# A change to a kernel

A Trainium2 kernel in raw Bass. Each change is traced through the code before it is run; then its result is given, and at the end why.

## The inputs

The reference program's inputs, by name, type and shape:

~~~text
x: float32 [32, 112, 256]
ctx_1024: float32 [32, 375, 256]
mask_BxS2_bk1: bool [32, 375]
L0_attn_q_a: float32 [16, 256, 64]
L0_attn_q_b: float32 [16, 64, 16]
L0_attn_k_a: float32 [16, 256, 64]
L0_attn_k_b: float32 [16, 64, 16]
L0_attn_v_w: float32 [256, 256]
L0_attn_v_b: float32 [256]
L0_attn_o_w: float32 [256, 256]
L0_attn_o_b: float32 [256]
L0_xattn_Wq: float32 [256, 512]
L0_xattn_Wkv: float32 [256, 1024]
L0_xattn_Wo: float32 [512, 256]
L0_xattn_ln_x_g: float32 [256]
L0_xattn_ln_x_b: float32 [256]
L0_xattn_ln_l_g: float32 [256]
L0_xattn_ln_l_b: float32 [256]
L0_xattn_ln_o_g: float32 [256]
L0_xattn_ln_o_b: float32 [256]
L0_ffn_router_w: float32 [256, 8]
L0_ffn_router_b: float32 [8]
L0_ffn_W1: float32 [8, 256, 128]
L0_ffn_b1: float32 [8, 128]
L0_ffn_W2: float32 [8, 128, 256]
L0_ffn_b2: float32 [8, 256]
L1_attn_W_DQ: float32 [256, 64]
L1_attn_W_UQ: float32 [64, 256]
L1_attn_W_QR: float32 [64, 128]
L1_attn_W_DKV: float32 [256, 64]
L1_attn_W_UK: float32 [64, 256]
L1_attn_W_UV: float32 [64, 256]
L1_attn_W_KR: float32 [256, 8]
L1_attn_W_O: float32 [256, 256]
L1_xattn_Wq: float32 [256, 256]
L1_xattn_Wk: float32 [256, 256]
L1_xattn_Wv: float32 [256, 256]
L1_xattn_Wo: float32 [256, 256]
L1_xattn_bo: float32 [256]
L1_ffn_wq: float32 [256, 256]
L1_ffn_wk: float32 [256, 256]
L1_ffn_wv: float32 [256, 256]
L1_ffn_wp: float32 [256, 256]
L1_ffn_wo: float32 [256, 256]
L1_ffn_ln1_g: float32 [256]
L1_ffn_ln1_b: float32 [256]
L1_ffn_ln2_g: float32 [256]
L1_ffn_ln2_b: float32 [256]
L1_ffn_sel_w: float32 [256, 32]
L1_ffn_keys: float32 [32, 256, 128]
L1_ffn_values: float32 [32, 128, 256]
~~~

## The kernel

This version passes the check below. Parts that the changes do not touch are left out, as marked.

~~~python
from contextlib import ExitStack
import numpy as np
import concourse.bass as bass
from concourse import mybir
F32 = mybir.dt.float32
U8 = mybir.dt.uint8
ACT = mybir.ActivationFunctionType
ALU = mybir.AluOpType
AX_X = mybir.AxisListType.X
P = 128
T = 112
D = 256
DC = D // P
H = 16
HD = D // H
SLOT = 32
HS = P // SLOT
HG = H // HS
S2 = 375
CC = 3
CK = S2 // CC
KQ = S2 + T
XH, XD = 8, 64
# ... lines 24 to 44 left out
REGION = TOKENS
# ... lines 46 to 112 left out
def bc(ap, axis, n):
    v = ap.unsqueeze(axis)
    shape = list(v.shape)
    shape[axis] = n
    return v.to_broadcast(shape)
class Chain:
    def __init__(self, eng, sem, once=None):
        self.eng, self.sem, self.once = eng, sem, once
# ... lines 121 to 142 left out
def over(eng, n, body, chain=None):
# ... lines 144 to 160 left out
def at_least(eng, sem, n):
    if not isinstance(n, int) or n > 0:
        eng.wait_ge(sem, n)
# ... lines 164 to 185 left out
def decoder(nc, t):
    NB = t["x"].shape[0]
    whole = ExitStack()
    with whole:
        def allocators(stack, tag):
            def sb(name, shape, dt=F32):
                return stack.enter_context(nc.sbuf_tensor(f"{tag}_{name}", shape, dt))
            def psum(name, shape=(P, 512)):
                return stack.enter_context(nc.psum_tensor(f"{tag}_{name}", list(shape), F32))
            sems = []
            def release():
                if sems:
                    nc.clear_and_free_semaphores(sems)
                    nc.all_engine_barrier()
            stack.callback(release)
            def sem(name):
                sems.append(nc.alloc_semaphore(f"{tag}_{name}"))
                return sems[-1]
            return sb, psum, sem
        sb, _, _ = allocators(whole, "g")
        X = sb("residual", [P, NB, D])
        C = sb("constants", [P, CONST_W])
        half = sb("minus_half", [P, 4])
        def const(name, parts=P):
            at, width = CONST[name]
            return C[0:parts, at:at + width]
        G = dict(NB=NB, X=X, constants=C, const=const, half=half, alloc=allocators, t=t)
        with ExitStack() as layer1:
            sb, _, sem = allocators(layer1, "d1")
            G["empty"], G["emptied"] = sb("empty", [P, D + 2]), sem("emptied")
            G["slots"] = nc.dram_tensor("expert_slots", [E1 * REGION + P, D + 2], F32).ap()
            G["replies"] = nc.dram_tensor("expert_replies", [TOKENS * K1 + P * TILES, D], F32).ap()
            G["slots0"] = nc.dram_tensor("first_slots", [E0 * REGION + P, D + 2], F32).ap()
            G["replies0"] = nc.dram_tensor("first_replies", [TOKENS * K0 + P * TILES0, D], F32).ap()
            G["emptied0"] = sem("emptied0")
            W1, ahead = layer1_weights(nc, G, layer1)
            with ExitStack() as ffn:
                M = first_weights(nc, G, ffn, W1)
                G["tables"] = dict(zero=[], loaded=sem("tables_loaded"))
                with ExitStack() as layer0:
                    W = load_layer0(nc, G, layer0, [M["everything"], ahead])
                    G["first"] = FirstDispatch(nc, G, layer0, M, W, W1)
# ... lines 228 to 235 stand in the diff
            routed_experts(nc, G, layer1, W1)
def rows_in_slots(w):
    return w.rearrange("(g a d) n -> a d g n", g=HG, a=HS)
def load_layer0(nc, G, stack, background):
    t, NB = G["t"], G["NB"]
    sb, _, sem = G["alloc"](stack, "w0")
    W = dict(wq=sb("wq", [P, DC, D]), wk=sb("wk", [P, DC, D]), wv=sb("wv", [P, DC, D]),
             wo=sb("wo", [P, DC, D]), vb=sb("vb", [P, DC]), ob=sb("ob", [P, D]),
             xq=sb("xq", [P, DC, 512]), xkv=sb("xkv", [P, DC, 1024]), xo=sb("xo", [P, 4, D]),
             lnx=sb("lnx", [P, 2, DC]), lnl=sb("lnl", [P, 2, DC]), lno=sb("lno", [P, 2, D]),
             ctx=[sb(f"ctx{i}", [P, CC, D]) for i in range(2)], mask=[sb(f"mask{i}", [P, S2], U8) for i in range(2)],
             ctx_loaded=[sem(f"ctx_loaded{i}") for i in range(2)], mask_loaded=[sem(f"mask_loaded{i}") for i in range(2)])
# ... lines 248 to 251 left out
    cross += [(W["lno"][:, i, :], t[f"L0_xattn_ln_o_{gb}"].partition_broadcast(P)) for i, gb in enumerate("gb")]
# ... lines 253 to 260 left out
    with ExitStack() as own:
        sbt, psum, sem = G["alloc"](own, "p0")
# ... lines 263 to 335 left out
def frames(eng, NB, body, chain=None, ahead=AHEAD, behind=BEHIND, turns=2, unroll=None):
# ... lines 337 to 354 left out
def attention(nc, G, stack, cfg):
    NB, const = G["NB"], G["const"]
    plan = cfg.plan
    U = plan.units
    sb, psum, sem = G["alloc"](stack, cfg.tag)
# ... lines 360 to 503 left out
        self.ahead, self.behind, self.turns, self.unroll = ahead, behind, turns, unroll
# ... lines 505 to 509 left out
class Timetable(Flow):
    def __init__(self, banks, steps, bankless, NB, turns, behind, grouped, until):
        super().__init__(banks, steps, bankless, ahead=NB, behind=behind, turns=turns)
        self.grouped, self.until, self.NB = grouped, until, NB
        self.spots = {}
        for e in range(NB + behind):
            for name in self.order:
                if self.due(name, e - self.age[name]):
                    self.spots[name, e - self.age[name]] = len(self.spots)
        self.n = -(-len(self.spots) // banks) * banks
    def due(self, name, b):
        if name in self.grouped and b % 4 != 3:
            return False
        return 0 <= b < self.until.get(name, self.NB)
    def spot_of(self, name, b):
        return self.spots[name, b], 0
def stream(nc, G, stack, cfg):
    NB, plan = G["NB"], cfg.plan
    sb, psum, sem = G["alloc"](stack, cfg.tag)
# ... lines 529 to 573 left out
        self.stats, self.mv = sb(f"stats{tag}", [P, 6]), sb(f"mv{tag}", [P, 2])
        self.var, self.rstd = sb(f"var{tag}", [P, 1]), sb(f"rstd{tag}", [P, 1])
        self.var_ready, self.rstd_ready = sem(f"var_ready{tag}"), sem(f"rstd_ready{tag}")
class Phase:
    pairs = False
    bounds = True
    scale = 1.0
# ... lines 581 to 583 left out
        self.nc, self.G, self.W = nc, G, W
        self.X, self.const = G["X"], G["const"]
        self.NB = G["NB"]
# ... lines 587 to 596 left out
    def allocate_norm(self, sb, sem, tag=""):
# ... lines 598 to 645 left out
    def ready(self, eng, name, b, claimed=None):
# ... lines 647 to 649 left out
    def ready_all(self, eng, names, b, claimed=None):
# ... lines 651 to 663 left out
        for _, name in last.values():
# ... lines 665 to 698 left out
class FirstDispatch:
# ... lines 700 to 702 left out
    PE = ("gT0", "gT1", "route", "rank")
# ... lines 704 to 706 left out
    def __init__(self, nc, G, stack, M, W, W1):
        self.nc, self.G, self.M = nc, G, M
        sb, _, _ = G["alloc"](stack, "d0")
        Q, E, K, NB = self.Q, E0, K0, G["NB"]
# ... lines 711 to 716 left out
        self.score, self.more, self.equal, self.run, self.again, self.taken, self.restart = (quarter("rv", 8 + i) for i in range(7))
# ... lines 718 to 721 left out
        self.stats = flat["ro"][:, 288:312].rearrange("p (q s) -> p q s", q=Q)
# ... lines 723 to 757 left out
    def pool(self, pool, name, b):
        gp = self.nc.gpsimd
        if name == "gpow":
            pool.wait_ge(self.var_ready, b // 4 + 1)
            gp.tensor_tensor(self.rstd[0:T, :], self.var[0:T, :], self.G["half"][0:T, 0:self.Q], ALU.pow).then_inc(self.rstd_ready, 1)
# ... lines 763 to 791 left out
                    ins = nc.tensor.matmul(bank[0:T, i * E:(i + 1) * E], self.xT[f][:, i * T:(i + 1) * T], self.M["route"][:, f, :],
                                           start=(f == 0), stop=(f == DC - 1))
# ... lines 794 to 813 left out
    def dve(self, dve, name, b, c, chain):
        nc, ring, phase, Q, E, K = self.nc, self.phase.ring, self.phase, self.Q, E0, K0
        X, g = self.G["X"], b // Q
        score, more, equal, run, again, taken = self.score, self.more, self.equal, self.run, self.again, self.taken
# ... lines 818 to 820 left out
        if name == "gstats":
            nc.vector.bn_stats(self.stats[0:T, b % Q, :], X[0:T, b, :]).then_inc(self.measured, 1)
# ... lines 823 to 846 left out
        elif name == "choose1":
# ... lines 848 to 860 left out
            chain.link(nc.vector.scalar_tensor_tensor(line(again), line(run), float(K), line(equal), ALU.is_le, ALU.mult))
            chain.link(nc.vector.tensor_tensor(more[0:T, :, :], more[0:T, :, :], again[0:T, :, :], ALU.add))
# ... lines 863 to 873 left out
        elif name == "choose2":
            c, _ = phase.plan.spot_of("rank", b)
# ... lines 876 to 880 left out
        elif name == "choose3":
# ... lines 882 to 889 left out
        elif name == "tag":
            self.landed(dve, b)
            dve.wait_ge(self.matched, g + 1)
            to = self.room(b)
            nc.vector.tensor_scalar(to[:, :, D], self.part("reply0", T)[:, 0:K], float(b * T * K), None, ALU.add)
            nc.vector.tensor_reduce(to[:, :, D + 1], self.match[0:T, b % Q, :, :], AX_X, ALU.add).then_inc(self.tagged, 1)
class LatentAttention(Phase):
    tag = "x0"
    scale = XD ** -0.5 * XD ** -0.5
# ... lines 899 to 911 stand in the diff
                              NB=self.NB, turns=2, behind=10, grouped=FirstDispatch.GROUPED, until=FirstDispatch.UNTIL)
    def allocate(self, sb, sem):
        self.norm, self.norm2 = self.allocate_norm(sb, sem), self.allocate_norm(sb, sem, "2")
        self.out_norm = self.allocate_norm(sb, sem, "3")
        self.cstats, self.cmv = sb("cstats", [P, CC, 6]), sb("cmv", [P, CC, 2])
        self.cvar, self.crstd = sb("cvar", [P, CC]), sb("crstd", [P, CC])
        self.cvar_ready, self.crstd_ready = sem("cvar_ready"), sem("crstd_ready")
        self.ctx, self.ctx_loaded = self.W["ctx"], self.W["ctx_loaded"]
        self.mask, self.mask_loaded = self.W["mask"], self.W["mask_loaded"]
        self.keep = sb("keep", [P, XK])
        self.xn, self.ctx_n = self.dispatch.spare, sb("ctx_n", [P, CC, D])
# ... lines 923 to 935 left out
        self.mask_used, self.set_up = sem("mask_used"), sem("set_up")
# ... lines 937 to 946 left out
    def pool_start(self, pool, chain):
        pool.memset(self.minus_one[:, :], -1.0).then_inc(self.power_ready, 1)
        pool.wait_ge(self.power_ready, 1)
        pool.memset(self.keep[:, S2:XK - 1], BIG).then_inc(self.set_up, 1)
        pool.memset(self.keep[:, XK - 1:XK], -BIG).then_inc(self.set_up, 1)
        pool.memset(self.kv[:, :, XK - 1:XK], 0.0).then_inc(self.set_up, 1)
# ... lines 953 to 1105 left out
    def act_start(self, act):
        self.arrived(act)
        act.wait_ge(self.set_up, 3)
        act.dma_start(self.G["slots"][E1 * REGION:E1 * REGION + P, :], self.G["empty"][:, :]).then_inc(self.G["emptied"], 16)
    def dve_start(self, dve, chain):
        self.arrived(dve)
        dve.wait_ge(self.set_up, 3)
    def dve(self, dve, name, b, par, c, body, chain):
        nc, ring, X = self.nc, self.ring, self.X
        ctx = self.ctx[par]
        if name in FirstDispatch.DVE:
            self.dispatch.dve(dve, name, b, c, chain)
        elif name == "stats":
            self.norm_stats(self.norm, X[0:T, b, :], chain)
            dve.wait_ge(self.ctx_loaded[par], loads(b, par))
# ... lines 1121 to 1171 left out
        elif name == "finish":
            project, at = self.plan.spot_of("project", b)
# ... lines 1174 to 1183 left out
def load_context(W, G, sp, batches, before_reuse=None):
    def load(b, par, before=None):
        if before is not None:
            before_reuse(before)
        sp.dma_start(W["ctx"][par][0:CK, :, :],
                     G["t"]["ctx_1024"][b].rearrange("(c p) d -> p c d", p=CK)).then_inc(W["ctx_loaded"][par], 16)
        sp.dma_start(W["mask"][par][0:T, :], G["t"]["mask"][b].partition_broadcast(T)).then_inc(W["mask_loaded"][par], 16)
# ... lines 1191 to 1280 left out
class CausalAttention(Streamed):
    tag = "a0"
    scale = HD ** -0.5
    def __init__(self, nc, G, W):
        super().__init__(nc, G, W)
        self.plan = Flow(4, [("stats", 0), ("scores", 2), ("f0", 3), ("k", 1), ("bound", 2), ("f1", 3), ("f2", 3), ("scale", 0),
                             ("top", 2), ("f3", 3), ("bias", 0), ("less", 2), ("onT", 4), ("q", 1), ("heads", 3), ("xT", 0),
                             ("v", 1), ("exp", 2), ("back", 3), ("project", 4)],
                         bankless=("stats", "scale", "bias", "scores", "bound", "top", "less", "exp"))
    def allocate(self, sb, sem):
# ... lines 1291 to 1300 left out
        self.xn_ready, self.set_up, self.x_biased = sem("xn_ready"), sem("set_up"), sem("x_biased")
        self.scored, self.bounded, self.topped = sem("scored"), sem("bounded"), sem("topped")
        self.lessened, self.exped = sem("lessened"), sem("exped")
    def sync(self, sp):
# ... lines 1305 to 1311 left out
        slots, empty = self.G["slots0"], self.G["empty"]
# ... lines 1313 to 1315 left out
        sp.dma_start(slots[E0 * REGION:E0 * REGION + P, :], empty[:, :]).then_inc(self.G["emptied0"], 16)
# ... lines 1317 to 1356 left out
    def act(self, act, name, b, par, c, body):
# ... lines 1358 to 1360 left out
        elif name == "q":
            bank = ring.take(act, c, body)
            for p in range(2):
                ins = nc.scalar.activation(self.q[par][:, p, :, :].rearrange("p f t -> p (f t)"), bank[:, 0:DC * T], ACT.Copy,
                                           scale=self.const("parity")[:, p:p + 1])
# ... lines 1366 to 1368 left out
        elif name == "v":
            if isinstance(b, int) and b == 0:
                act.wait_ge(self.set_up, 2)
            self.copy_out(act, c, body, self.v[par][0:T, :, 0:HD],
                          lambda bank: bank[0:T, 0:D].rearrange("t (h d) -> t h d", h=H))
        elif name == "exp":
            act.wait_ge(self.lessened, b + 1)
            self.reuse(act, "f3", b)
            nc.scalar.activation(self.probs[0:T, :, :], self.held[0:T, :, :], ACT.Exp, scale=self.scale).then_inc(self.exped, 1)
# ... lines 1378 to 1390 left out
    def dve(self, dve, name, b, par, c, body, chain):
# ... lines 1392 to 1396 left out
        elif name == "scale":
            self.reuse(dve, "xT", b)
            self.norm_scale(dve, self.norm, b, self.xn[0:T, :], X[0:T, b, :]).then_inc(self.xn_ready, 1)
            if isinstance(b, int) and b == 0:
                for i in range(2):
                    nc.vector.memset(self.v[i][:], 1.0).then_inc(self.set_up, 1)
        elif name == "bias":
            nc.vector.tensor_tensor(X[0:T, b, :], X[0:T, b, :], self.W["ob"][0:T, :], ALU.add).then_inc(self.x_biased, 1)
        elif name == "bound":
            dve.wait_ge(self.scored, b + 1)
            at_least(dve, self.exped, b)
            nc.vector.scalar_tensor_tensor(
                self.held[0:T, :, :].rearrange("t (j i) k -> t j (i k)", j=HS),
                self.scores[0:T, :].rearrange("t (j c) -> t j c", c=512)[:, :, 0:4 * T], -BIG,
                bc(self.const("keep0", T), 1, HS), ALU.max, ALU.min).then_inc(self.bounded, 1)
# ... lines 1412 to 1420 left out
        elif name == "project":
            dve.wait_ge(self.x_biased, b + 1)
            self.dve_project(dve, b, c, body)
class RotaryAttention(Streamed):
    tag = "a1"
    scale = 24 ** -0.5
    def __init__(self, nc, G, W):
        super().__init__(nc, G, W)
        self.plan = Flow(4, [("stats", 0), ("scores", 2), ("turnk", 1), ("onT", 4), ("scale", 0), ("q", 1), ("heads", 3),
                             ("bound", 2), ("kc", 1), ("xT", 0), ("turnq", 1), ("v", 1), ("c", 0), ("kr", 0), ("exp", 2),
                             ("project", 4), ("back", 3)])
    def allocate(self, sb, sem):
# ... lines 1433 to 1435 left out
        self.c, self.kr, self.q_raw = sb("c", [P, T]), sb("kr", [P, T]), sb("q_raw", [P, HG, T])
        self.q_plain, self.q_turned = sb("q_plain", [P, HG, T]), sb("q_turned", [P, HG, T])
        self.kr_plain, self.kr_turned = sb("kr_plain", [P, T]), sb("kr_turned", [P, T])
        self.q = [sb(f"q{i}", [P, HG, T]) for i in range(2)]
        self.k = [sb(f"k{i}", [P, HG, T]) for i in range(2)]
        self.v = [sb(f"v{i}", [P, H, SLOT]) for i in range(2)]
        self.clipped = sb("clipped", [P, HS, HG * T])
        self.probsT = [sb(f"probsT{i}", [P, HS, HG * T]) for i in range(2)]
        self.xn_ready, self.q_ready = sem("xn_ready"), sem("q_ready")
        self.set_up, self.scored, self.clipped_ready, self.exped = sem("set_up"), sem("scored"), sem("clipped_ready"), sem("exped")
    def sync(self, sp):
# ... lines 1447 to 1452 stand in the diff
    def dve_start(self, dve, chain):
        pass
    def pool(self, pool, name, b, par, chain):
        if name == "stats":
            self.norm_power(pool, self.norm, b)
    def pe(self, pe, name, b, par, c, body):
        nc, ring, W = self.nc, self.ring, self.W
        if name == "scores":
            pe.wait_ge(self.q_ready, b + 1)
            self.ready(pe, "kc", b)
            at_least(pe, self.clipped_ready, b)
            for g in range(HG):
# ... lines 1465 to 1479 left out
        elif name in ("q", "kc"):
# ... lines 1481 to 1483 left out
            for g in range(HG):
# ... lines 1485 to 1487 left out
        elif name in ("turnq", "turnk"):
# ... lines 1489 to 1491 left out
            ring.filled(nc.tensor.matmul(bank[:, 0:src.shape[1]], self.const("turnA"), src, start=True, stop=True), c)
# ... lines 1493 to 1509 left out
    def act(self, act, name, b, par, c, body):
# ... lines 1511 to 1518 left out
        elif name == "v":
            if isinstance(b, int) and b == 0:
                act.wait_ge(self.set_up, 2)
            self.copy_out(act, c, body, self.v[par][0:T, :, 0:HD],
                          lambda bank: bank[0:T, 0:D].rearrange("t (h d) -> t h d", h=H))
        elif name == "exp":
            act.wait_ge(self.clipped_ready, b + 1)
            self.nc.scalar.activation(self.probsT[par][0:T, :, :], self.clipped[0:T, :, :], ACT.Exp,
                                      scale=self.scale).then_inc(self.exped, 1)
# ... lines 1528 to 1531 left out
    def dve(self, dve, name, b, par, c, body, chain):
        nc, ring, X, const = self.nc, self.ring, self.X, self.const
        if name == "stats":
            self.norm_stats(self.norm, X[0:T, b, :], chain)
        elif name == "scale":
            self.reuse(dve, "xT", b)
            self.norm_scale(dve, self.norm, b, self.xn[0:T, :], X[0:T, b, :]).then_inc(self.xn_ready, 1)
            if isinstance(b, int) and b == 0:
                for i in range(2):
                    nc.vector.memset(self.v[i][:], 1.0).then_inc(self.set_up, 1)
        elif name == "bound":
            dve.wait_ge(self.scored, b + 1)
            at_least(dve, self.exped, b)
            nc.vector.scalar_tensor_tensor(self.clipped[0:T, :, :],
                                           self.scores[0:T, :].rearrange("t (a c) -> t a c", c=512)[:, :, 0:HG * T], -80.0,
                                           bc(const("keep1T", T), 1, HS), ALU.max, ALU.min).then_inc(self.clipped_ready, 1)
        elif name == "turnq":
            bank = ring.take(dve, c, body)
            chain.link(nc.vector.tensor_tensor(self.q_plain[:], self.q_raw[:], bc(const("cosA"), 1, HG), ALU.mult))
            ring.freed(nc.vector.tensor_tensor(self.q_turned[:], bank[:, 0:HG * T].rearrange("p (g t) -> p g t", g=HG),
                                               bc(const("sinA"), 1, HG), ALU.mult), c)
            ring.emptied(dve, c, body)
            nc.vector.tensor_tensor(self.q[par][:], self.q_turned[:], self.q_plain[:], ALU.add).then_inc(self.q_ready, 1)
        elif name == "turnk":
            bank = ring.take(dve, c, body)
            chain.link(nc.vector.tensor_tensor(self.kr_plain[:, :], self.kr[:, :], const("cosA"), ALU.mult))
            ring.freed(nc.vector.tensor_tensor(self.kr_turned[:, :], bank[:, 0:T], const("sinA"), ALU.mult), c)
# ... lines 1559 to 1561 left out
        elif name == "kc":
            bank = ring.take(dve, c, body)
            ring.freed(nc.vector.tensor_tensor(self.k[par][:], bank[:, 0:HG * T].rearrange("p (g t) -> p g t", g=HG),
                                               bc(self.kr_turned[:, :], 1, HG), ALU.add), c)
        elif name == "back":
            self.dve_back(dve, b, c, body, chain)
        elif name == "project":
            self.dve_project(dve, b, c, body)
class ContextAttention(Streamed):
    tag = "x1"
    scale = HD ** -0.5
    def __init__(self, nc, G, W):
        super().__init__(nc, G, W)
        self.plan = Flow(4, [("g0", 3), ("h0", 3), ("headsB", 5), ("g1", 3), ("h1", 3), ("k0", 1), ("stats", 0),
                             ("tr0", 4), ("v0", 2), ("scale", 0), ("q", 1), ("tr1", 4), ("back0", 5), ("back1", 5),
                             ("k1", 1), ("g2", 3), ("h2", 3), ("onT", 5), ("ctx0", 0), ("g3", 3), ("ctx1", 0), ("h3", 3),
                             ("xT", 0), ("v1", 2), ("rope", 1), ("tr2", 4), ("v2", 2), ("put", 3), ("project", 5),
                             ("headsA", 4)],
                         bankless=("tr0", "tr1", "tr2", "g0", "h0", "g1", "h1", "g2", "h2", "g3", "h3", "rope", "stats", "scale"),
                         ahead=8, behind=5, turns=3, unroll=12)
    def allocate(self, sb, sem):
# ... lines 1583 to 1589 stand in the diff
        self.kq_part, self.kq = sb("kq_part", [P, DC, KQ]), sb("kq", [P, DC, KQ])
        self.slots = [sb(f"slots{i}", [P, HG, KQ]) for i in range(N)]
        self.v = [sb(f"v{i}", [P, CC, H, SLOT]) for i in range(N)]
# ... lines 1593 to 1599 stand in the diff
        self.flipped_ready, self.exped = sem("flipped_ready"), sem("exped")
        self.place_ready = sem("place_ready")
    def sync(self, sp):
        NB, ctx = self.NB, self.G["t"]["ctx_1024"]
        def load(b, par):
            sp.dma_start(self.ctx[par][0:CK, :, :],
                         ctx[b].rearrange("(c p) d -> p c d", p=CK)).then_inc(self.ctx_loaded, 16)
        def place(b, par):
            sp.wait_ge(self.place_ready, b + 1)
            for half in range(2):
# ... lines 1610 to 1621 stand in the diff
        pass
    def pe_start(self, pe):
        pass
    def dve_start(self, dve, chain):
        pass
    def place_half(self, eng, half, par):
        for r in range(2):
            for a in range(HS):
# ... lines 1630 to 1651 stand in the diff
    def pe(self, pe, name, b, par, c, body):
        nc, ring, W = self.nc, self.ring, self.W
        slots = self.slots[par]
        if name in ("g0", "g1", "g2", "g3", "h0", "h1", "h2", "h3"):
# ... lines 1656 to 1663 stand in the diff
                ins = nc.tensor.matmul(self.scores[0:T, 512 * a:512 * a + S2], slots[slot, g, S2:KQ], slots[slot, g, 0:S2],
                                       start=True, stop=True)
            ins.then_inc(self.scored[half], 1)
        elif name == "put":
            bank = ring.claim(pe, c, body)
            pe.wait_ge(self.wide_ready, b + 1)
            for g in range(HG):
                ins = nc.tensor.transpose(bank[:, g * T:(g + 1) * T], self.top_wide[0:T, g, :],
                                          self.const("ident", T)[:, 0:T])
            ring.filled(ins, c)
        elif name[0:2] == "tr":
# ... lines 1675 to 1678 left out
            for g in range(HG):
                for a in range(HS):
                    slot = slice(SLOT * a, SLOT * (a + 1))
                    ins = nc.tensor.matmul(self.scores[0:CK, 512 * a + g * T:512 * a + (g + 1) * T],
                                           slots[slot, g, i * CK:(i + 1) * CK], self.q[slot, g, :], start=True, stop=True)
            ins.then_inc(self.flipped_ready, 1)
        elif name in ("ctx0", "ctx1"):
            f = int(name[3])
            bank = ring.claim(pe, c, body)
            if f == 0:
                pe.wait_ge(self.ctx_loaded, 16 * (b + 1))
            for i in range(CC):
                ins = nc.tensor.transpose(bank[:, i * CK:(i + 1) * CK], self.ctx[par][0:CK, i, f * P:(f + 1) * P],
                                          self.const("ident", CK)[:, 0:CK])
# ... lines 1693 to 1697 left out
        elif name in ("k0", "k1"):
            bank = ring.claim(pe, c, body)
            g = int(name[1])
            if g == 0:
                self.ready_all(pe, ("ctx0", "ctx1"), b, c)
            for f in range(DC):
                ins = nc.tensor.matmul(bank[:, 0:S2], W["ck"][:, f, g * P:(g + 1) * P], self.ctxT[par][:, f, :],
# ... lines 1705 to 1709 left out
        elif name in ("headsA", "headsB"):
            bank = ring.claim(pe, c, body)
            pe.wait_ge(self.exped, (b + 1) * CC)
# ... lines 1713 to 1715 left out
            for g in range(2):
                for i in range(CC):
                    for a in range(HS):
                        h = HS * (first + g) + a
                        ins = nc.tensor.matmul(bank[SLOT * a:SLOT * (a + 1), g * T:(g + 1) * T], self.v[par][0:CK, i, h, :],
                                               self.probsT[0:CK, i, a, (first + g) * T:(first + g + 1) * T],
                                               start=(i == 0), stop=(i == CC - 1))
            ring.filled(ins, c)
        elif name in ("back0", "back1"):
# ... lines 1725 to 1727 left out
            for g in range(2):
                ins = nc.tensor.transpose(bank[0:T, g * P:(g + 1) * P],
                                          self.heads_raw[:, (first + g) * T:(first + g + 1) * T], self.const("ident"))
            ring.filled(ins, c)
        elif name == "onT":
            bank = ring.claim(pe, c, body)
            self.ready_all(pe, ("back0", "back1"), b, c)
            for f in range(DC):
                ins = nc.tensor.transpose(bank[:, f * T:(f + 1) * T],
                                          self.normed[0:T, f * 8:(f + 1) * 8, :].rearrange("t h d -> t (h d)"),
                                          self.const("ident", T)[:, 0:T])
            ring.filled(ins, c)
        elif name == "project":
            self.pe_project(pe, b, c, body, W["co"])
    def act(self, act, name, b, par, c, body):
        if name in ("ctx0", "ctx1"):
            self.copy_out(act, c, body, self.ctxT[par][:, int(name[3]), :], lambda bank: bank[:, 0:S2])
        elif name == "xT":
            self.copy_out(act, c, body, self.xT[:].rearrange("p f t -> p (f t)"), lambda bank: bank[:, 0:DC * T])
        elif name == "q":
            at_least(act, self.turned, b)
            self.copy_out(act, c, body, self.kq_raw[:, :, S2:KQ], lambda bank: bank[:, 0:DC * T].rearrange("p (g t) -> p g t", g=DC))
        elif name in ("k0", "k1"):
            if name == "k0":
                at_least(act, self.turned, b)
            self.copy_out(act, c, body, self.kq_raw[:, int(name[1]), 0:S2], lambda bank: bank[:, 0:S2])
            if name == "k1":
                self.ready_all(act, ("q", "k0", "k1"), b)
                for i in range(2):
# ... lines 1757 to 1764 stand in the diff
            i = int(name[2])
            act.wait_ge(self.flipped_ready, b * CC + i + 1)
            if i == 0:
                self.reuse(act, "headsB", b)
            self.nc.scalar.activation(self.probsT[0:CK, i, :, :],
                                      self.scores[0:CK, :].rearrange("t (a c) -> t a c", c=512)[:, :, 0:HG * T], ACT.Exp,
                                      scale=self.scale).then_inc(self.exped, 1)
        elif name in ("headsA", "headsB"):
# ... lines 1773 to 1777 left out
    def bank_free(self, pe, name, b):
        if name[0] in "gh":
            g = int(name[1])
            at_least(pe, self.maxed["gh".index(name[0])], b * HG + g)
            at_least(pe, self.exped, (b - 1) * CC + (2 if g > 1 else 0))
        else:
            i = int(name[2])
            at_least(pe, self.exped, b * CC + i)
            n = (b + 1) * HG + (HG if i == 2 else 2)
            for half in range(2):
                pe.wait_ge(self.maxed[half], min(n, self.NB * HG) if isinstance(b, int) else n)
    def dve(self, dve, name, b, par, c, body, chain):
        nc, ring, X, const = self.nc, self.ring, self.X, self.const
        if name == "stats":
            self.norm_stats(self.norm, X[0:T, b, :], chain)
        elif name == "scale":
            self.reuse(dve, "xT", b)
            self.norm_scale(dve, self.norm, b, self.xn[0:T, :], X[0:T, b, :]).then_inc(self.xn_ready, 1)
            nc.vector.tensor_tensor(X[0:T, b, :], X[0:T, b, :], self.W["cb"][0:T, :], ALU.add).then_inc(self.x_biased, 1)
        elif name in ("g0", "g1", "g2", "g3", "h0", "h1", "h2", "h3"):
            g, half = int(name[1]), "gh".index(name[0])
            dve.wait_ge(self.scored[half], b * HG + g + 1)
            nc.vector.tensor_reduce(self.top[0:T, g, 2 * half:2 * half + 2],
# ... lines 1801 to 1808 stand in the diff
                wide = self.top_wide[0:T, :, :].rearrange("t g (a s) -> t g a s", s=SLOT)[:, :, :, HD]
                nc.vector.tensor_scalar(wide, self.top[0:T, :, :], -1.0, None, ALU.mult).then_inc(self.wide_ready, 1)
        elif name == "rope":
            self.ready_all(dve, ("q", "k0", "k1"), b)
            nc.vector.tensor_tensor(self.kq_part[:], self.kq_raw[:], bc(const("cosX"), 1, DC), ALU.mult)
            dve.wait_ge(self.swapped, 32 * (b + 1))
            at_least(dve, self.slotted, 256 * b)
            chain.link(nc.vector.tensor_tensor(self.kq[:], self.kq_swapped[:], bc(const("sinX"), 1, DC), ALU.mult))
            nc.vector.tensor_tensor(self.kq[:], self.kq[:], self.kq_part[:], ALU.add).then_inc(self.turned, 1)
        elif name == "put":
            bank = ring.take(dve, c, body)
            at_least(dve, self.flipped_ready, b * CC)
            ring.freed(nc.vector.tensor_tensor(self.q[:], bank[:, 0:HG * T].rearrange("p (g t) -> p g t", g=HG),
                                               self.slots[par][:, :, S2:KQ], ALU.add), c)
# ... lines 1823 to 1832 left out
        elif name == "project":
            dve.wait_ge(self.x_biased, b + 1)
            self.dve_project(dve, b, c, body)
class Dispatch:
    Q, CHOSEN, SENT, ROOMS = 4, 28, 24, 3
    GROUPED = ("gnorm", "gpow", "gscale", "gT0", "gT1", "route", "choose1", "rank", "choose2", "choose3")
    UNTIL = {**dict.fromkeys(GROUPED + ("gstats",), CHOSEN), **dict.fromkeys(("tag", "gcopy", "gs0", "gs1", "gs2", "gs3"), SENT)}
    PE = ("gT0", "gT1", "route", "rank")
    ACT = ("gT0", "gT1", "route", "gcopy")
    DVE = ("gstats", "gnorm", "gscale", "choose1", "choose2", "choose3", "tag")
    POOL = ("gpow", "gs0", "gs1", "gs2", "gs3")
    def __init__(self, nc, G, layer1, W1):
        self.nc, self.G = nc, G
        sb, _, _ = G["alloc"](layer1, "d2")
        Q, E, t = self.Q, E1, G["t"]
        self.route, self.ln = sb("route", [P, DC, E]), sb("ln", [P, 2, DC])
# ... lines 1849 to 1856 left out
        self.again, self.taken = quarter("cb", 0), quarter("cb", 1)
# ... lines 1858 to 1871 left out
        self.stats, self.mv = sb("gstats", [P, Q, 6]), sb("gmv", [P, Q, 2])
# ... lines 1873 to 1896 left out
    def pool(self, pool, name, b):
        gp = self.nc.gpsimd
        if name == "gpow":
            pool.wait_ge(self.var_ready, b // 4 + 1)
            gp.tensor_tensor(self.rstd[0:T, :], self.var[0:T, :], self.G["half"][0:T, 0:self.Q], ALU.pow).then_inc(self.rstd_ready, 1)
# ... lines 1902 to 1939 left out
    def act(self, act, name, b, c):
        nc, ring, Q = self.nc, self.phase.ring, self.Q
        g = b // Q
        if name in ("gT0", "gT1"):
# ... lines 1944 to 1947 left out
            ring.freed(nc.scalar.activation(self.xT[f], bank[:, 0:Q * T], ACT.Identity, bias=self.ln[:, 1, f:f + 1],
                                            scale=self.ln[:, 0, f:f + 1]), c)
# ... lines 1950 to 1958 left out
    def dve(self, dve, name, b, c, chain):
        nc, ring, phase, Q, E, K = self.nc, self.phase.ring, self.phase, self.Q, E1, K1
        S, g = self.G["S2"], b // Q
        score, more, equal, run, again, taken = self.score[g % 2], self.more[g % 2], self.equal, self.run, self.again, self.taken
# ... lines 1963 to 1965 left out
        if name == "gstats":
            phase.ready(dve, "project", b)
            nc.vector.bn_stats(self.stats[0:T, b % Q, :], S[0:T, b, :]).then_inc(self.measured, 1)
# ... lines 1969 to 2030 left out
class RelativeAttention(Streamed):
    tag = "r1"
    scale = HD ** -0.5
# ... lines 2034 to 2036 left out
        self.plan = Timetable(4, [("stats", 0), ("q", 1), ("scores", 3), ("gs0", 12), ("add", 3), ("scale", 0), ("f0", 4),
                                  ("top", 3), ("k", 1), ("f1", 4), ("gT0", 6), ("f2", 4), ("gT1", 6), ("f3", 4),
                                  ("onT", 5), ("again", 0), ("less", 3), ("gs1", 12), ("route", 6), ("rank", 7),
                                  ("pos0", 1), ("copy0", 1), ("heads", 4), ("project", 5), ("choose1", 6), ("choose2", 7),
                                  ("choose3", 8), ("gstats", 5), ("gnorm", 5), ("gpow", 5), ("tag", 11), ("xT", 0),
                                  ("pos1", 1), ("gs2", 12), ("back", 4), ("gscale", 5), ("copy1", 1), ("exp", 3),
# ... lines 2043 to 2047 left out
    def allocate(self, sb, sem):
        self.allocate_end(sb, sem)
        N = self.plan.turns
# ... lines 2051 to 2068 left out
        self.xn_ready, self.set_up, self.scored, self.added = sem("xn_ready"), sem("set_up"), sem("scored"), sem("added")
        self.topped, self.lessened, self.exped = sem("topped"), sem("lessened"), sem("exped")
        self.dispatch.allocate(self, sb, sem)
    def sync(self, sp):
# ... lines 2073 to 2084 left out
        N = self.plan.turns
# ... lines 2086 to 2097 left out
    def pool(self, pool, name, b, par, chain):
        n, gp = self.norm, self.nc.gpsimd
        if name == "stats":
# ... lines 2101 to 2104 left out
            gp.tensor_tensor(self.square[0:T, :], n.rstd[0:T, :], n.rstd[0:T, :], ALU.mult).then_inc(self.powered, 1)
            pool.wait_ge(self.powered, b * 3 + 1)
            gp.tensor_tensor(self.square[0:T, :], self.square[0:T, :], n.mv[0:T, 1:2], ALU.mult).then_inc(self.powered, 1)
            pool.wait_ge(self.powered, b * 3 + 2)
            gp.tensor_tensor(self.square[0:T, :], self.square[0:T, :], self.eps[0:T, :], ALU.add).then_inc(self.powered, 1)
# ... lines 2110 to 2121 left out
    def pe(self, pe, name, b, par, c, body):
# ... lines 2123 to 2129 left out
        elif name == "scores":
            self.ready(pe, "k", b)
            pe.wait_ge(self.positioned[1], b + 2 if not isinstance(b, int) else min(b + 2, self.NB))
# ... lines 2133 to 2168 left out
    def act(self, act, name, b, par, c, body):
# ... lines 2170 to 2179 left out
        elif name == "v":
            if isinstance(b, int) and b == 0:
                act.wait_ge(self.set_up, self.plan.turns)
# ... lines 2183 to 2191 left out
        elif name == "exp":
            act.wait_ge(self.lessened, b + 1)
            self.reuse(act, "f3", b)
            nc.scalar.activation(self.probs[0:T, :, :], self.biased[0:T, :, :], ACT.Exp, scale=self.scale).then_inc(self.exped, 1)
# ... lines 2196 to 2203 left out
    def dve(self, dve, name, b, par, c, body, chain):
# ... lines 2205 to 2209 left out
        elif name == "again":
# ... lines 2211 to 2213 left out
            if isinstance(b, int) and b == 0:
                for i in range(self.plan.turns):
                    nc.vector.memset(self.v[i][:], 1.0).then_inc(self.set_up, 1)
# ... lines 2217 to 2244 left out
def layer1_weights(nc, G, stack):
    t = G["t"]
    sb, _, sem = G["alloc"](stack, "w1")
# ... lines 2248 to 2252 left out
    R = 64
# ... lines 2254 to 2259 left out
    slots = [(heads(W["aq"], 0, R)[:, :, 0:HD], t["L1_attn_W_UQ"].rearrange("r (h d) -> r h d", h=H)),
# ... lines 2261 to 2275 left out
def run_attention(nc, G, kind, W):
    with ExitStack() as stack:
        (stream if isinstance(kind, type) and issubclass(kind, (Streamed, LatentAttention)) else attention)(nc, G, stack, kind(nc, G, W))
def first_weights(nc, G, stack, W1):
    t = G["t"]
    sb, _, sem = G["alloc"](stack, "e0")
# ... lines 2282 to 2294 left out
def first_experts(nc, G, M, W1, ahead):
    NB, X, const = G["NB"], G["X"], G["const"]
    E, K, Q, R, N = E0, K0, 4, 8, 6
# ... lines 2298 to 2300 left out
    slots, replies, spare = G["slots0"], G["replies0"], E * REGION
    weights, b2, part = M["weights"], M["b2"], there.part
    with ExitStack() as stack:
        sb, psum, sem = G["alloc"](stack, "m0")
# ... lines 2305 to 2324 left out
        gathered, added, positions = [sem(f"gathered{i}") for i in range(N)], sem("added"), sem("positions")
# ... lines 2326 to 2328 left out
        def _(sp):
            sp.wait_ge(tabled, 2)
            for j in range(TILES0):
# ... lines 2332 to 2340 left out
                sp.dma_start(rows[:, s, :], slots[bass.ds(firsts[s], P), :]).then_inc(loaded[s], 16)
# ... lines 2342 to 2430 left out
        def _(act):
# ... lines 2432 to 2445 left out
            def reply(j):
# ... lines 2447 to 2449 left out
                nc.scalar.activation(rows[:, R + j % R, 0:D], bank[j % 2][:, 0:D], ACT.Copy,
                                     scale=rows[:, j % R, D + 1:D + 2]).then_inc(reply_ready, 1)
# ... lines 2452 to 2457 left out
        def _(dve):
# ... lines 2459 to 2507 left out
            for i in range(NB // 2):
                dve.wait_ge(gathered[i % N], 16 * (i // N + 1))
                view = X[0:T, 2 * i:2 * i + 2, :]
                chain.link(nc.vector.tensor_tensor(view, view, pairs[0:T, i % N, :, 0:D], ALU.add))
                nc.vector.tensor_tensor(view, view, pairs[0:T, i % N, :, D:2 * D], ALU.add).then_inc(added, 1)
def routed_experts(nc, G, layer1, W1):
    t, NB, X, S, const = G["t"], G["NB"], G["X"], G["S2"], G["const"]
    E, K, Q = E1, K1, 4
# ... lines 2516 to 2519 left out
    R = 12
    slots, replies, spare = G["slots"], G["replies"], E * REGION
    with ExitStack() as stack:
        sb, psum, sem = G["alloc"](stack, "m1")
        weights, route, ln = sb("weights", [P, E, 512]), there.route, there.ln
# ... lines 2525 to 2527 left out
        stats = sb("stats", [P, Q, 6])
# ... lines 2529 to 2535 left out
        again, held, taken = quarter("rk", 0), there.held, quarter("rk", 3)
# ... lines 2537 to 2568 left out
        def _(sp):
# ... lines 2570 to 2573 left out
            for j in range(TILES):
# ... lines 2575 to 2583 left out
                sp.dma_start(rows[:, s, :], slots[bass.ds(firsts[s], P), :]).then_inc(loaded[s], 16)
# ... lines 2585 to 2669 left out
        def _(act):
# ... lines 2671 to 2678 left out
            for f in range(DC):
                act.wait_ge(turned, f + 1)
                nc.scalar.activation(xT[:, f, :], bank[f][:, 0:Q * T], ACT.Identity, bias=ln[:, 1, f:f + 1],
                                     scale=ln[:, 0, f:f + 1]).then_inc(xT_ready, 1)
# ... lines 2683 to 2691 left out
            def reply(j):
# ... lines 2693 to 2695 left out
                nc.scalar.activation(rows[:, R + j % R, 0:D], bank[j % 2][:, 0:D], ACT.Copy,
                                     scale=rows[:, j % R, D + 1:D + 2]).then_inc(reply_ready, 1)
# ... lines 2698 to 2843 left out
~~~

## The check

Each version is built for the chip and then run in the instruction-level simulator with its race detector on. The run must end, and the outputs must be finite and agree with the reference within bounds. A version can fail by a data race, a semaphore race, a deadlock, NaN or inf, wrong values, a read of memory that it has not written, or a refusal by the build. The simulator fills memory that was never written with NaN and refuses most reads of bytes that still belong to an earlier tile. The race detector takes semaphore waits and drains, with what follows from them, as order. Queue order serves between TensorE's matmuls and transposes, except in the row-tile case below; on another engine it does not order a compute instruction's write after an earlier compute instruction's read, whatever the distance. It also counts as data races, when nothing orders them, two engines on one PSUM bank and 32-partition quadrant, reads included; two matmuls from different row tiles of one tiling mode into one bank and quadrant; and two Pool instructions in which different Q7 cores both read or both write the same 16 partitions, the cores being counted from each operand's start partition. A wait on an engine's compute instruction covers its earlier compute instructions. Most reads of SBUF or PSUM bytes last written under another tensor's name are refused, padding included.

## Change 1, to the kernel above

~~~diff
--- before.py
+++ after.py
@@ -228,8 +228,11 @@
                     run_attention(nc, G, CausalAttention, W)
                     run_attention(nc, G, LatentAttention, W)
                     first_experts(nc, G, M, W1, ahead)
-            run_attention(nc, G, RotaryAttention, W1)
-            run_attention(nc, G, ContextAttention, W1)
+            with ExitStack() as both:
+                sb, _, sem = allocators(both, "c1")
+                G["contexts"], G["context_loaded"] = [sb(f"context{i}", [P, CC, D]) for i in range(3)], sem("context_loaded")
+                run_attention(nc, G, RotaryAttention, W1)
+                run_attention(nc, G, ContextAttention, W1)
             G["S2"] = allocators(layer1, "l1")[0]("stream2", [P, NB, D])
             G["dispatch"] = Dispatch(nc, G, layer1, W1)
             run_attention(nc, G, RelativeAttention, W1)
@@ -899,13 +902,14 @@
     def __init__(self, nc, G, W):
         super().__init__(nc, G, W)
         self.dispatch = G["first"]
-        self.plan = Timetable(4, [("s0", 2), ("s1", 2), ("heads0", 3), ("k0", 1), ("k1", 1), ("s2", 2), ("heads1", 3), ("q0", 1),
-                                  ("n0", 2), ("q1", 1), ("n1", 2), ("f0", 2), ("v0", 1), ("f1", 2), ("f2", 2), ("f3", 2),
-                                  ("n2", 2), ("stats", 0), ("gscale", 4), ("s3", 2), ("k2", 1), ("v1", 1), ("gT0", 4), ("k3", 1),
-                                  ("n3", 2), ("gs0", 10), ("v2", 1), ("gT1", 4), ("f4", 2), ("f5", 2), ("again", 0), ("project", 3),
-                                  ("route", 5), ("f6", 2), ("f7", 2), ("scale", 0), ("rank", 6), ("choose2", 6), ("finish", 3),
-                                  ("v3", 1), ("ctx0", 0), ("ctx1", 0), ("lat", 0), ("gstats", 3), ("gnorm", 3), ("gpow", 3),
-                                  ("choose1", 5), ("choose3", 6), ("tag", 9), ("gcopy", 9), ("gs1", 10)],
+        self.plan = Timetable(4, [("s0", 2), ("s1", 2), ("heads0", 3), ("k0", 1), ("k1", 1), ("s2", 2), ("heads1", 3),
+                                  ("q0", 1), ("f0", 2), ("gs0", 10), ("n0", 2), ("n1", 2), ("v0", 1), ("f1", 2), ("f2", 2),
+                                  ("s3", 2), ("f3", 2), ("k2", 1), ("n2", 2), ("v1", 1), ("v2", 1), ("f4", 2), ("gscale", 4),
+                                  ("n3", 2), ("stats", 0), ("f5", 2), ("rank", 6), ("gT0", 4), ("gs1", 10), ("gT1", 4),
+                                  ("again", 0), ("k3", 1), ("project", 3), ("route", 5), ("v3", 1), ("f6", 2), ("choose2", 6),
+                                  ("q1", 1), ("scale", 0), ("finish", 3), ("ctx0", 0), ("f7", 2), ("ctx1", 0), ("gstats", 3),
+                                  ("lat", 0), ("gnorm", 3), ("gpow", 3), ("choose3", 6), ("tag", 9), ("gcopy", 9),
+                                  ("choose1", 5)],
                               bankless=("stats", "again", "scale", "finish", "s0", "s1", "s2", "s3", "n0", "n1", "n2", "n3",
                                         "gstats", "gnorm", "gpow", "gscale", "choose1", "choose2", "choose3", "tag", "gcopy",
                                         "gs0", "gs1"),
@@ -1447,6 +1451,9 @@
         late = self.W["late"]
         for dst, src in late["loads"]:
             sp.dma_start(dst, src).then_inc(late["loaded"], 16)
+        for b, context in enumerate(self.G["contexts"]):
+            sp.dma_start(context[0:CK, :, :], self.G["t"]["ctx_1024"][b].rearrange("(c p) d -> p c d", p=CK)).then_inc(
+                self.G["context_loaded"], 16)
         sp.wait_ge(late["loaded"], 16 * len(late["loads"]))
     def act_start(self, act):
         pass
@@ -1583,7 +1590,7 @@
         self.norm = self.allocate_norm(sb, sem)
         self.allocate_end(sb, sem)
         N = self.plan.turns
-        self.ctx = [sb(f"ctx{i}", [P, CC, D]) for i in range(N)]
+        self.ctx = self.G["contexts"]
         self.ctxT = [sb(f"ctxT{i}", [P, DC, S2]) for i in range(N)]
         self.xn, self.xT = sb("xn", [P, D]), sb("xT", [P, DC, T])
         self.kq_raw, self.kq_swapped = sb("kq_raw", [P, DC, KQ]), sb("kq_swapped", [P, DC, KQ])
@@ -1593,7 +1600,7 @@
         self.top, self.top_wide = sb("top", [P, HG, HS]), sb("top_wide", [P, HG, P])
         self.q = sb("q", [P, HG, T])
         self.probsT = sb("probsT", [P, CC, HS, HG * T])
-        self.ctx_loaded, self.swapped, self.slotted = sem("ctx_loaded"), sem("swapped"), sem("slotted")
+        self.ctx_loaded, self.swapped, self.slotted = self.G["context_loaded"], sem("swapped"), sem("slotted")
         self.xn_ready, self.x_biased, self.turned, self.set_up = sem("xn_ready"), sem("x_biased"), sem("turned"), sem("set_up")
         self.wide_ready = sem("wide_ready")
         self.scored, self.maxed = [sem(f"scored{i}") for i in range(2)], [sem(f"maxed{i}") for i in range(2)]
@@ -1610,12 +1617,11 @@
                 self.place_half(sp, half, par)
         def body(e, par):
             N = self.plan.turns
-            if not isinstance(e, int) or e + 1 < NB:
+            if not isinstance(e, int) or N <= e + 1 < NB:
                 self.ready(sp, "ctx0", e)
                 load(e + 1, (par + 1) % N)
             if not isinstance(e, int) or 0 <= e - 1 < NB:
                 place(e - 1, (par - 1) % N)
-        load(0, 0)
         frames(sp, NB - 1, body, ahead=self.plan.ahead - 1, behind=self.plan.behind + 1,
                turns=self.plan.turns, unroll=self.plan.unroll)
     def act_start(self, act):
@@ -1630,22 +1636,24 @@
                 src = 64 * half + 8 * (HS * r + a)
                 dst = SLOT * a + 8 * half
                 eng.dma_start(self.slots[par][dst:dst + 8, r::2, :], self.kq[src:src + 8, :, :]).then_inc(self.slotted, 16)
-    def set_up_tiles(self, pool):
+    def set_up_tiles(self, i):
         gp = self.nc.gpsimd
-        for i in range(self.plan.turns):
-            gp.tensor_copy(self.slots[i][:, :, 0:S2], bc(bc(self.const("row16"), 1, HG)[:, :, 0], 2, S2)).then_inc(self.set_up, 1)
-            gp.memset(self.slots[i][:, :, S2:KQ], 0.0).then_inc(self.set_up, 1)
-            gp.memset(self.v[i][:], 1.0).then_inc(self.set_up, 1)
-        gp.memset(self.top_wide[:], 0.0).then_inc(self.set_up, 1)
+        gp.tensor_copy(self.slots[i][:, :, 0:S2], bc(bc(self.const("row16"), 1, HG)[:, :, 0], 2, S2)).then_inc(self.set_up, 1)
+        gp.memset(self.slots[i][:, :, S2:KQ], 0.0).then_inc(self.set_up, 1)
+        gp.memset(self.v[i][:], 1.0).then_inc(self.set_up, 1)
+        if i == 0:
+            gp.memset(self.top_wide[:], 0.0).then_inc(self.set_up, 1)
+    def tiles_set_up(self, eng, b):
+        if isinstance(b, int) and b < self.plan.turns:
+            eng.wait_ge(self.set_up, 3 * (b + 1) + 1)
     def pool(self, pool, name, b, par, chain):
         if name == "stats":
             self.norm_power(pool, self.norm, b)
-            if isinstance(b, int) and b == 0:
-                self.set_up_tiles(pool)
+            if isinstance(b, int) and 1 <= b <= self.plan.turns:
+                self.set_up_tiles(b - 1)
         elif name == "rope":
             pool.wait_ge(self.turned, b + 1)
-            if isinstance(b, int) and b == 0:
-                pool.wait_ge(self.set_up, 3 * self.plan.turns + 1)
+            self.tiles_set_up(pool, b)
             if not isinstance(b, int) or b > 2:
                 pool.wait_ge(self.flipped_ready, CC * (b - 2))
             pool.sem_inc(self.place_ready, 1)
@@ -1656,8 +1664,7 @@
             g, half = int(name[1]), "gh".index(name[0])
             if name == "g0":
                 pe.wait_ge(self.slotted, 256 * (b + 1))
-                if isinstance(b, int) and b == 0:
-                    pe.wait_ge(self.set_up, 3 * self.plan.turns + 1)
+                self.tiles_set_up(pe, b)
             self.bank_free(pe, name, b)
             for a in range(2 * half, 2 * half + 2):
                 slot = slice(SLOT * a, SLOT * (a + 1))
@@ -1757,8 +1764,7 @@
                     act.dma_start(self.kq_swapped[64 * i:64 * (i + 1), :, :],
                                   self.kq_raw[64 * (1 - i):64 * (2 - i), :, :]).then_inc(self.swapped, 16)
         elif name in ("v0", "v1", "v2"):
-            if isinstance(b, int) and b == 0:
-                act.wait_ge(self.set_up, 3 * self.plan.turns + 1)
+            self.tiles_set_up(act, b)
             self.copy_out(act, c, body, self.v[par][0:CK, int(name[1]), :, 0:HD],
                           lambda bank: bank[0:CK, 0:D].rearrange("t (h d) -> t h d", h=H))
         elif name[0:2] == "tr":
@@ -1801,8 +1807,7 @@
                                     self.scores[0:T, 1024 * half:1024 * (half + 1)].rearrange("t (a c) -> t a c", c=512)[:, :, 0:S2],
                                     AX_X, ALU.max).then_inc(self.maxed[half], 1)
             if name == "h3":
-                if isinstance(b, int) and b == 0:
-                    dve.wait_ge(self.set_up, 3 * self.plan.turns + 1)
+                self.tiles_set_up(dve, b)
                 for half in range(2):
                     dve.wait_ge(self.maxed[half], b * HG + HG)
                 self.reuse(dve, "put", b)
~~~

### Trace

1. The diff, in order.
- `decoder`: a stack `both` with `context0..2` ([P, 3, 256] F32 each) and one semaphore `context_loaded`, alive over Rotary and Context.
- `LatentAttention` plan: the same steps in another order, so other bank spots.
- Rotary `sync`: three DMAs from `ctx_1024[0..2]` into `contexts[0..2]`, each adding 16 to `context_loaded`.
- Context `allocate`: `self.ctx` and `self.ctx_loaded` become the shared objects.
- Context `sync`: `load(0, 0)` goes; the guard becomes `N <= e + 1 < NB`.
- `set_up_tiles(i)`: one turn per call, called from Pool `stats` of b = 1..3; `tiles_set_up` replaces the waits in Pool, PE, ACT and DVE.

2. Plan names. The old list has s0-3, n0-3, k0-3, q0-1, v0-3, f0-7, heads0-1, ctx0-1, lat, stats, again, scale, project, finish and the g/route/rank/choose/tag steps. The new one has each of them once with the same ages. `Timetable` counts spots from this list, so the total is unchanged.

3. Does the new order break the dispatch dependencies? `choose1` (age 5) now comes last, after `choose2` and `choose3` (age 6). For b = 3, `choose1` is in frame 8, `rank` and `choose2` in frame 9: still earlier by a frame. `rank` precedes `choose2`, and `route` (frame 8) precedes `choose1` (frame 8). `gnorm`, `gpow` (frame 6) precede `gscale` (frame 7). `tag`, `gcopy` (age 9) precede `gs0`, `gs1` (age 10). `choose2` and `finish` get their spots from `spot_of`, not a constant. These hold.

4. `f0` now stands before `n0`, where it stood after. Whether `f0` consumes what `n0` makes, and on which engines the halves run, is in left-out lines. This point stays open and carries no finding.

5. Space. The three contexts take 3 × 3 × 256 × 4 = 9216 bytes per partition. Context held the same amount before, so its total is unchanged; Rotary gains 9216, but its full total cannot be formed from the printed lines.

6. Set-up counts. Call i = 0 makes three increments plus `top_wide`, giving 4; i = 1 gives 7; i = 2 gives 10. `tiles_set_up(b)` waits for 3(b+1)+1 = 4, 7, 10. All increments come from Pool in its order, so each threshold has one meaning, and `top_wide` falls within the first 4. The counts agree.

7. Can Pool block on its own set-up? In frame 1 `("stats", 0)` comes before `("rope", 1)`: stats with b = 1 runs `set_up_tiles(0)`, then rope with b = 0 waits for 4. Frame 2 gives 7 before rope(1), frame 3 gives 10 before rope(2). The Pool `stats` step needs only the DVE's variance of that batch, and DVE `stats` precedes DVE `rope` in the frame, so no cycle shows. With `ahead=8` these trips belong to the early frames, where b would be a Python integer; the body of `frames` is left out.

8. Who may touch tiles before set-up? SP's `place` waits for `place_ready`, raised by Pool after its own `tiles_set_up` wait. PE `g0`, ACT `v0..2` and DVE `h3` wait directly. The `slots`, `v` and `top_wide` of a turn are therefore initialised before use. For b ≥ 3 the slot was already waited for at b − 3 by the same engine. The Pool operands all start at partition 0 with 128 partitions, so every core keeps its own share. Closed.

9. Context reload. With N = 3, e = 0 and 1 issue nothing. At e = 2 SP does `self.ready(sp, "ctx0", 2)` and then `load(3, 0)`. PE's ctx0(2) had to pass `wait_ge(self.ctx_loaded, 48)`, the total of the first three loads, so load 3 cannot mix with them. PE's ctx0(0) and ctx1(0) are earlier on that queue than ctx0(2), so writing `ctx[0]` again comes after its readers. From load 3 on, one load at a time is in flight, and 16(b+1) is exact.

10. The first three loads. Rotary's `sync` issues
`for b, context in enumerate(self.G["contexts"]): sp.dma_start(...).then_inc(self.G["context_loaded"], 16)`
with no wait between trips. All three may be in flight at once on one semaphore, with increments summing to 48. PE ctx0(0) then runs `pe.wait_ge(self.ctx_loaded, 16 * (b + 1))`, which is ≥ 16, and ctx0(1) is ≥ 32. Which increments satisfy 16?

11. Does SP's queue order the completions? The Trainium skill's DMA page says completion is not FIFO per issuing engine, that a DMA's engines finish independently, and that two DMAs in flight on one semaphore let a wait for the first be met by the second's increments; it asks for one semaphore per in-flight slot. Here the source shape has 125 partitions (`CK`), so each DMA may use fewer than 16 engines, with the sequencer posting the rest at once. Load 1's and 2's early increments can thus make up the 16 while load 0 is still landing. Only 48 is unambiguous.

12. Does anything between issue and first use wait for 48? Rotary's SP next does `sp.wait_ge(late["loaded"], ...)`, which is another semaphore and covers the late loads only. The `release` callback at the end of a phase does `clear_and_free_semaphores` and an `all_engine_barrier`; `context_loaded` belongs to `both`, so it is not cleared there, and a barrier of engines is not a wait on the completion count of these DMAs of SP. What ends the Rotary block inside `stream` is left out, but no printed line waits for `context_loaded` before ctx0(0).

13. Would elapsed time help? The whole Rotary phase runs between issue and use, so by the clock the semaphore probably reads 48 already and the values would be right. The check, however, takes semaphore waits and drains as order, not elapsed time. The waits at 16 and 32 can each be met by different sets of increments.

14. Before the change this could not occur: `load(0, 0)` was alone, and each `load(e + 1)` stood behind `self.ready(sp, "ctx0", e)`, hence behind a wait for all earlier increments. The removed prologue took that pacing with it for batches 0 to 2.

15. Other effects of the shared semaphore: its final count is 16·NB, waited for by the last ctx0, and it is cleared only after Context has ended. No second fault shows there.

16. Weighing. Set-up counts, Pool order and buffer reuse close; the plan's `f0`/`n0` order is unresolved. The strongest finding is the wait of 16, then 32, on `context_loaded` with three unordered DMAs incrementing it. It holds on every schedule as an ordering fault, though the data would likely have landed. The read of `ctx[0]` is also unordered with load 0, but the ambiguous wait is its cause and is met first. The forecast is a semaphore race at Context's first `ctx0`.

Verdict before the run: it fails with a semaphore race (chance of passing: 19 in 100).

### Result

The version failed with a semaphore race.

~~~text
SemaphoreRace: PE (I-18793) waits for semaphore $105 c1_context_loaded >= 16, which can be met by SP (I-16917) (incremented it to 16) and also by SP (I-16919) (incremented it to 48): on hardware the wait may pass after either.
~~~

## Trying a fix

Steps 10 to 12 found it: $105 is `context_loaded`, I-18793 is PE's `ctx0` wait for 16, and SP's I-16917 and I-16919 are two of Rotary's three unordered loads. The early waits must count all 48.

~~~diff
--- before.py
+++ after.py
@@ -1694,5 +1694,5 @@
             bank = ring.claim(pe, c, body)
             if f == 0:
-                pe.wait_ge(self.ctx_loaded, 16 * (b + 1))
+                pe.wait_ge(self.ctx_loaded, 16 * (max(b + 1, self.plan.turns) if isinstance(b, int) else b + 1))
             for i in range(CC):
                 ins = nc.tensor.transpose(bank[:, i * CK:(i + 1) * CK], self.ctx[par][0:CK, i, f * P:(f + 1) * P],
~~~

Batches 0 to 2 now wait for 48, which needs every prefetch. Load 3 is issued only after `ready(sp, "ctx0", 2)`, so its increment to 64 follows those waits; later counts stay 16(b+1). No space or semaphore is added, and no cycle arises, since all three loads are issued in Rotary. The risks are a hidden fault in the reordered Latent plan and the assumption that early `b` values are Python integers. Chance of passing: 85 in 100.

The patched version passed the check.

The pass confirms that a wait for 48 at batches 0 to 2 removes the ambiguity, and bears out Python-integer batches there; the patched version was not run on a chip. It cures the fault and keeps the three loads in flight together. It gives up the overlap of `ctx0` of batch 0 with loads 1 and 2. One semaphore per context tile would avoid that. The message prints no source lines, but only Rotary's three loads can bring this semaphore to 16 and to 48: Context's first own load stands behind `self.ready(sp, "ctx0", 2)`, whose body is left out, and would bring it to 64.

## Why change 1 failed

The deciding rule is the message's: a wait is refused when an increment that it does not count can help to meet it in place of one that it counts, and is ordered neither after the wait nor after the increments that it counts. In the passing kernel `load(0, 0)` went alone, and each later load stood behind `self.ready(sp, "ctx0", e)`.

The hazard exists on a chip, but the Rotary phase lies between issue and use, so whether stale data would be read is not run.

The trace in hindsight. The forecast was right. Steps 10 and 11 decided it: three unwaited DMAs on one semaphore, and the DMA page's rule on shared semaphores.

The last sentence of step 14 is false: "The removed prologue took that pacing with it". `load(0, 0)` paced nothing. Loads 1 and 2 lost `self.ready(sp, "ctx0", e)` because the guard became `N <= e + 1 < NB`, and the Rotary loop has no wait in its place.

Steps 4, 7, 9 and 12 lean on left-out bodies (`f0`/`n0`, `norm_power`, `frames`, `ready`, `stream`). The patched version passes the check with all those lines unchanged, which settles the `f0`/`n0` order, the space and the set-up counts for the check.

To carry over. When loads that were paced one at a time are hoisted into a prefetch loop but keep one cumulative semaphore, check that the first reader waits for the full count of all loads in flight, that each later DMA is issued only after the reader's wait or after the earlier ones' full count, or that each has its own semaphore, before trusting waits at 16, 32 and so on.
